# Two image layers: convolution with MLP, then convolution with selective scan

A Trainium2 kernel in raw Bass, and a series of changes to it. Each change is traced through the code, then its result is given.

`layer0` runs a banded convolution, a normalisation and an MLP with a residual, and stores its result in DRAM; `layer1` convolves that result and runs a scan over seven bands of 448 pixels. In `layer1` each group of four images takes 84 steps, twelve per band, and every engine issues its own list of calls per step, ordered against the other engines' lists only by semaphore counts. During a band the engines also prepare the next: `project`, `keep_xd`, `split`, `delta_rows`, `softplus` and `sum_delta` build the step sizes. In a group's last band, PE's `back` also transposes the next group's 21 runs and ACT's `silus` moves them into `xs`. The transposes rotate over four PSUM banks, `back_banks = ps_prep + ps_front`, and share the two `ps_prep` banks with `project` and `delta_rows`.

## The inputs

The reference program's inputs, by name, type and shape:

~~~text
x: float32 [32, 96, 56, 56]
L0_conv_conv_w: float32 [96, 1, 7, 7]
L0_conv_conv_b: float32 [96]
L0_conv_ln_g: float32 [96]
L0_conv_ln_b: float32 [96]
L0_conv_w1: float32 [96, 384]
L0_conv_b1: float32 [384]
L0_conv_w2: float32 [384, 96]
L0_conv_b2: float32 [96]
L0_conv_layer_scale: float32 [96, 1, 1]
L1_conv_conv_w: float32 [96, 1, 5, 5]
L1_conv_conv_b: float32 [96]
L1_conv_x_proj_w: float32 [14, 96]
L1_conv_dt_w: float32 [96, 6]
L1_conv_dt_b: float32 [96]
L1_conv_A_logs: float32 [96, 4]
L1_conv_Ds: float32 [96]
~~~

## The kernel

This version passes the check below. Parts that the changes do not touch are left out, as marked.

~~~python
from contextlib import ExitStack
import numpy as np
import concourse.bass as bass
from concourse import mybir
F32 = mybir.dt.float32
F32R = mybir.dt.float32r
ALU = mybir.AluOpType
ACT = mybir.ActivationFunctionType
AX_X = mybir.AxisListType.X
ds = bass.ds
IMAGES, C, H, W = 32, 96, 56, 56
L = H * W
GI = 4
GROUPS = IMAGES // GI
ROWS = 2
TOK = ROWS * W
IMG_BLK = H // ROWS
BLOCKS = GI * IMG_BLK
BLKS = 4
BT = BLKS * TOK
BANDS = L // BT
UNITS = GI * BANDS
BANK = 512
CQ = 4
QUNITS = C // CQ
TW = 4
# ... lines 27 to 33 left out
FF = 4 * C
FT = FF // 128
FS = 2
LN_EPS = 1e-5
CHUNK = 7
CHUNKS = BLOCKS // CHUNK
# ... lines 40 to 44 left out
CB = 32
CBS = C // CB
# ... lines 47 to 49 left out
HALVES = 2
SLABS = 3
AHEAD = 5
ZSTEPS = 4
U_SLOTS = 4
U_AHEAD = U_SLOTS - 1
B_AHEAD = U_AHEAD + 1
DA_SLOTS = 4
N, R = 4, 6
EPS = 1e-9
TILES = GI * C // 128
STEPS = TILES * N
XB = 32
DT0 = 4 * GI
XD = N * XB
assert GI == N and DT0 + 2 * R <= XB
def window_copy(win, ps_stage, n):
    i, part = n // TURNS1, n % TURNS1
    a, z = part * TW, min((part + 1) * TW, NWIN1)
    return (win[:, :, i, a:z].rearrange("p c w -> p w c"),
            ps_stage[n % 2][0:WIN1, 0:(z - a) * C].rearrange("p (w c) -> p w c", c=C))
def layer0(nc, groups, x, t1, consts, x1):
    xrow = x.rearrange("b c h w -> (b c) (h w)")
    ximg = x.rearrange("b c h w -> (b c) h w")
    with ExitStack() as ctx:
        def sb(name, shape, dt=F32):
            return ctx.enter_context(nc.sbuf_tensor(name, shape, dt))
        def pb(name):
            return ctx.enter_context(nc.psum_tensor(name, [128, BANK], F32))
        def sem(name):
            return ctx.enter_context(nc.semaphore(name))
# ... lines 81 to 160 left out
        def staged(k):
            return conv[0:C, :, :].rearrange("p b c -> p (b c)")[:, (k - 1) * L:k * L]
        BORDERS = 4
        TURNS = GI * TURNS1
        TURN = {BANDS * (i - 1) + 3 + k: i * TURNS1 + 2 * k for i in range(1, GI) for k in range(TURNS1 // 2)}
        PREPARED = 5
        last = groups - 1
        @block.sync
        def _(sp):
# ... lines 170 to 179 left out
            def load_image(f, i):
                sp.dma_start(xpad[:, PAD1:PAD1 + H, PAD1:PAD1 + W],
                             ximg[ds((f * GI + i) * C, C), :, :]).then_inc(xpad_ready, 16)
            def load_taps(q):
                slot = q % SLOTS1
                sp.dma_start(taps[slot][:, :, :, :], t1[q]).then_inc(taps_ready[slot], 16)
            def load_xres(f, u):
                sp.dma_start(xres[u % 2][:, :],
                             xrow[ds((f * GI + u // BANDS) * C, C), (u % BANDS) * BT:(u % BANDS + 1) * BT]
                             ).then_inc(xres_ready[u % 2], 16)
            sp.dma_start(*loads[0]).then_inc(ident_in, 16)
# ... lines 191 to 201 left out
            def group(g, more):
# ... lines 203 to 205 left out
                for q in range(QUNITS):
                    if more or q + SLOTS1 < QUNITS:
                        sp.wait_ge(conv_done, g * QUNITS + q + 1)
                        load_taps((q + SLOTS1) % QUNITS)
                for u in range(UNITS):
                    if more and (u == 0 or u % BANDS == BANDS - 1) and (u + 1) // BANDS + 1 < GI:
                        i = (u + 1) // BANDS + 1
                        sp.wait_ge(win_turned, (g + 1) * TURNS + TURNS1 * i)
                        load_image(g + 1, i)
                    sp.wait_ge(x1_done, g * UNITS + u + 1)
                    sp.dma_start(x1[ds((g * GI + u // BANDS) * C, C), (u % BANDS) * BT:(u % BANDS + 1) * BT],
                                 x1o[u % 2][:, :]).then_inc(x1_stored[u % 2], 16)
                    if u + 2 < UNITS:
# ... lines 219 to 233 left out
            def rstd(g, c):
                pool.wait_ge(ln_var_ready, g * CHUNKS + c + 1)
                nc.gpsimd.tensor_tensor(ln_rstd[c % 2][:, :], ln_var[c % 2][:, :], minus_half[:, :],
                                        ALU.pow).then_inc(rstd_ready, 1)
            def h_low_part(g, u):
                pool.wait_ge(h_high_ready, (g * UNITS + u) * FS + 2)
                nc.gpsimd.tensor_tensor(h_low[u % 2][:, 1, :], act_h[u % 2][:, 1, :], h_high[u % 2][:, 1, :],
                                        ALU.subtract).then_inc(h_low_ready[1], 1)
            def group(g):
                rstd(g, 0)
                rstd(g, 1)
                for u in range(UNITS):
                    h_low_part(g, u)
                    for c, step in ln_at[u]:
                        if step == 4:
                            rstd(g, c)
# ... lines 250 to 252 left out
        def _(dve):
# ... lines 254 to 274 left out
            def keep_windows(f, n):
                dve.wait_ge(win_turned, f * TURNS + n + 1)
                nc.vector.tensor_copy(*window_copy(win, ps_stage, n)).then_inc(win_kept_dve, 1)
            def channel_sums(g, k):
                dve.wait_ge(conv_kept, g * QUNITS + 2 * k + 2)
                nc.vector.tensor_reduce(ln_part[:, :, k], conv[:, :, 2 * k * CQ:(2 * k + 2) * CQ], AX_X,
                                        ALU.add).then_inc(ln_part_ready, 1)
            def ln(g, c, step):
# ... lines 283 to 300 left out
                elif step == 4:
                    dve.wait_ge(ln_ss_ready, n)
                    nc.vector.tensor_scalar(ln_var[k][:, :], ln_ss[k][:, :], 1.0 / C, LN_EPS, ALU.mult,
                                            ALU.add).then_inc(ln_var_ready, 1)
                else:
                    dve.wait_ge(rstd_ready, n)
                    nc.vector.tensor_tensor(blocks, blocks, ln_rstd[k][:, :].unsqueeze(2).broadcast_to(wide),
                                            ALU.mult).then_inc(ln_scaled, 1)
            def normed(g, u):
                dve.wait_ge(hn_high_ready, g * UNITS + u + 1)
                nc.vector.tensor_tensor(hn_low[u % 2][:, :], ps_back[u % 2][0:C, 0:BT], hn_high[u % 2][:, :],
                                        ALU.subtract).then_inc(hn_ready, 1)
            def residual(g, u):
                dve.wait_ge(down_done, g * UNITS + u + 1)
                dve.wait_ge(xres_ready[u % 2], (g * (UNITS // 2) + u // 2 + 1) * 16)
                dve.wait_ge(x1_stored[u % 2], (g * (UNITS // 2) + u // 2 + 1) * 16)
                nc.vector.scalar_tensor_tensor(x1o[u % 2][:, :], ps_down[0:C, 0:BT], b2[:, 0:1],
                                               xres[u % 2][:, :], ALU.add, ALU.add).then_inc(x1_done, 1)
            def h_low_part(g, u):
                dve.wait_ge(h_high_ready, (g * UNITS + u) * FS + 1)
                nc.vector.tensor_tensor(h_low[u % 2][:, 0, :], act_h[u % 2][:, 0, :], h_high[u % 2][:, 0, :],
                                        ALU.subtract).then_inc(h_low_ready[0], 1)
            def group(g, more):
                for q in range(QUNITS):
                    dve.wait_ge(conv_done, g * QUNITS + q + 1)
                    nc.vector.tensor_tensor(
# ... lines 327 to 329 left out
                        ALU.add).then_inc(conv_kept, 1)
                    if q > 0 and q % 2 == 0:
                        channel_sums(g, q // 2 - 1)
                channel_sums(g, QUNITS // 2 - 1)
# ... lines 334 to 343 left out
                for u in range(UNITS):
                    if u + 1 < UNITS:
                        normed(g, u + 1)
                    if more and u in TURN:
                        keep_windows(g + 1, TURN[u])
                    for c, step in ln_at[u]:
# ... lines 350 to 358 left out
            for n in range(0, TURNS, 2):
                keep_windows(0, n)
                k = n // TURNS1 + 1
                if n == k * TURNS1 - 2 and k < GI:
                    dve.wait_ge(staged_in, 16 * (GI - 1))
                    dve.wait_ge(win_turned, k * TURNS1)
# ... lines 365 to 372 left out
        def _(act):
            def keep_windows(f, n):
                act.wait_ge(win_turned, f * TURNS + n + 1)
                nc.scalar.activation(*window_copy(win, ps_stage, n), ACT.Copy).then_inc(win_kept_act, 1)
            def square(g, c):
                act.wait_ge(ln_centred, g * CHUNKS + c + 1)
                nc.scalar.activation(sq[c % 2][:, :, :], conv[:, c * CHUNK:(c + 1) * CHUNK, :],
                                     ACT.Square).then_inc(sq_ready, 1)
            def hn_high_part(g, u):
                act.wait_ge(back_done, g * UNITS + u + 1)
                nc.scalar.activation(hn_high[u % 2][:, :], ps_back[u % 2][0:C, 0:BT],
                                     ACT.Copy).then_inc(hn_high_ready, 1)
            def gelu(g, u):
                if u >= 2:
                    act.wait_ge(down_done, g * UNITS + u - 1)
                for t in range(FT):
                    act.wait_ge(up_done, (g * UNITS + u) * FT + t + 1)
                    nc.scalar.activation(act_h[u % 2][:, t, :], ps_up[t][:, 0:BT], ACT.Gelu,
                                         bias=b1[:, t:t + 1]).then_inc(gelu_done, 1)
            def h_high_part(g, u, t):
                act.wait_ge(gelu_done, (g * UNITS + u) * FT + t + 1)
                nc.scalar.activation(h_high[u % 2][:, t, :], act_h[u % 2][:, t, :], ACT.Copy).then_inc(h_high_ready, 1)
            def group(g, more):
# ... lines 396 to 405 left out
                for u in range(UNITS):
                    gelu(g, u)
                    if more and u == 0:
                        keep_windows(g + 1, 7)
                    if u + 1 < UNITS:
                        hn_high_part(g, u + 1)
                    for t in range(FS):
                        h_high_part(g, u, t)
                    if more and u in TURN:
                        keep_windows(g + 1, TURN[u] + 1)
                    for c in range(2, CHUNKS):
# ... lines 417 to 426 left out
        def _(pe):
            def turn_windows(f, first, n):
                i, part = n // TURNS1, n % TURNS1
                if part == 0:
                    pe.wait_ge(xpad_ready, (f * GI + i + 1) * 16)
                if n >= 2:
                    pe.wait_ge((win_kept_dve, win_kept_act)[n % 2], f * (TURNS // 2) + n // 2)
                elif not first:
                    pe.wait_ge(conv_kept, f * QUNITS)
                pixels = xpad[:, :, :].rearrange("p r w -> p (r w)")
# ... lines 437 to 455 left out
            def back(g, u):
                pe.wait_ge(ln_scaled, g * CHUNKS + (u * BLKS + BLKS - 1) // CHUNK + 1)
                if u >= 2:
                    pe.wait_ge(hn_ready, g * UNITS + u - 1)
                for j in range(BLKS):
                    mm = nc.tensor.transpose(ps_back[u % 2][0:C, j * TOK:(j + 1) * TOK],
                                             conv[:, u * BLKS + j, :], ident[0:TOK, 0:TOK])
                mm.then_inc(back_done, 1)
# ... lines 464 to 490 left out
            def group(g, more):
# ... lines 492 to 499 left out
                for u in range(UNITS):
                    up(g, u)
                    if more and u == 0:
                        for n in (6, 7):
                            turn_windows(g + 1, False, n)
                    if u + 1 < UNITS:
                        back(g, u + 1)
                    if more and u in TURN:
                        turn_windows(g + 1, False, TURN[u])
                        turn_windows(g + 1, False, TURN[u] + 1)
# ... lines 510 to 525 left out
def layer1(nc, groups, x1, t2, consts, out):
    x1img = x1.rearrange("r (h w) -> r h w", h=H)
    with ExitStack() as ctx:
        def sb(name, shape, dt=F32):
            return ctx.enter_context(nc.sbuf_tensor(name, shape, dt))
        def pb(name):
            return ctx.enter_context(nc.psum_tensor(name, [128, BANK], F32))
        def sem(name):
            return ctx.enter_context(nc.semaphore(name))
# ... lines 535 to 577 left out
        back_done = sem("back2_done")
        xs_kept = sem("xs_kept")
        xd_done = sem("xd_done")
        xd_ready = sem("xd_ready")
# ... lines 582 to 586 left out
        xpad_zero = sem("x1pad_zero")
        z_step = sem("z_step")
        delta_ready = sem("delta_ready")
        dxs_ready = sem("dxs_ready")
        d_a_ready = sem("d_a_ready")
        b_ready = sem("b_ready")
        c_ready = sem("c_ready")
        clamp_done = sem("clamp_done")
        q_done = sem("q_done")
        u_done = sem("u_done")
        gated = sem("gated")
        b_kept = sem("b_kept")
        h_done = sem("h_done")
        hc_done = sem("hc_done")
        q_kept = sem("q_kept")
        h_kept = sem("h_kept")
        y_done = sem("y_done")
        y_kept = sem("y_kept")
        y_stored = [sem(f"y_stored{i}") for i in range(2)]
        block = ctx.enter_context(nc.Block())
        last = groups - 1
        CONSTS = 16 * 8
        BORDERS = 4
        PREPARED = 2 + TILES + 3
        S = BANDS * STEPS
        RUNS = BANDS * TILES
        FRONT = CBS * (GI * TURNS2 + CB // CQ)
        turns = [[("turn", cb, i, p) for i in range(GI) for p in range(TURNS2)] for cb in range(CBS)]
        units = list(turns[0])
        assert len(turns[0]) == CB // CQ
        for cb in range(CBS):
            for cu in range(CB // CQ):
                units.append(("conv", cb, cu, 0))
                if cb + 1 < CBS:
                    units.append(turns[cb + 1][cu])
        pieces = [(i, piece) for i in range(FRONT) for piece in range(1 if units[i][0] == "turn" else HALVES)]
        assert len(pieces) <= S - STEPS
        last_piece = {i: s for s, (i, _) in enumerate(pieces)}
        step_of = [s for s, (i, piece) in enumerate(pieces) if piece == 0]
        turn_unit = [units.index(("turn", k // GI, k % GI, TURNS2 - 1)) for k in range(CBS * GI)]
        conv_unit = [units.index(("conv", k // (CB // CQ), k % (CB // CQ), 0)) for k in range(QUNITS)]
        back_at = {0: range(0, 4), 1: range(4, 6), 8: range(6, 10), 9: range(10, 14), 11: range(14, 21)}
        silu_at = {1: (0, 6), 9: (6, 14), 11: (14, 21)}
        back_banks = ps_prep + ps_front
        PROJECT_AT = (0, 1, 2)
        XD_AT = 3
        SPLIT_AT = 4
        DELTA_AT = [(4,6,8)] * (BANDS - 1) + [(4, 5, 6)]
        Z_AT = [(5,7,9)] * (BANDS - 1) + [(5, 6, 7)]
        SUM_AT = (7, 9, 11)
        def parts_slot(b):
            return 2 if b == 0 else b % 2
        def next_band(g, b):
            return (g, b + 1) if b + 1 < BANDS else (g + 1, 0)
        @block.sync
        def _(sp):
            sp.dma_start(ident[:, :], consts["ident"]).then_inc(ident_in, 16)
            small = [(xproj[:, :, :], consts["xproj"]),
                     (xs[:, 0, 0:2 * TILES * 128], consts["sel"]),
                     (xs[:, 1, 0:TILES * 128], consts["dtw"]),
                     (ds_col[:, :], consts["ds"]), (dt_bias[:, :], consts["dt_bias"]),
                     (conv_bias[:, :], consts["cb2"]), (low_rows[:, :], consts["low_rows"]),
                     (a_neg[:, :, :], consts["a_logs"])]
            def load_slab(f, first, k):
                if k >= SLABS:
                    sp.wait_ge(front_done, f * FRONT + turn_unit[k - SLABS] + 1)
                elif not first:
                    sp.wait_ge(front_done, (f - 1) * FRONT + turn_unit[k - SLABS] + 1)
                rows = slice(CB * (k % SLABS), CB * (k % SLABS) + CB)
                sp.dma_start(xpad[rows, PAD2:PAD2 + H, PAD2:PAD2 + W],
                             x1img[ds((f * GI + k % GI) * C + CB * (k // GI), CB), :, :]
                             ).then_inc(slab_ready[k % SLABS], 16)
            def load_taps(f, first, k):
                if k >= SLOTS2:
                    sp.wait_ge(front_done, f * FRONT + conv_unit[k - SLOTS2] + 1)
                elif not first:
                    sp.wait_ge(front_done, (f - 1) * FRONT + conv_unit[k - SLOTS2] + 1)
                sp.dma_start(taps[k % SLOTS2][:, :, :, :], t2[k]).then_inc(taps_ready[k % SLOTS2], 16)
            loads = [(load_slab, k, turn_unit[k] - TURNS2 + 1) for k in range(CBS * GI)]
            loads += [(load_taps, k, conv_unit[k]) for k in range(QUNITS)]
            loads.sort(key=lambda load: load[2])
            sp.wait_ge(xpad_zero, BORDERS)
            for n, (load, k, _) in enumerate(loads):
                if n == SLABS:
                    for dst, src in small:
                        sp.dma_start(dst, src).then_inc(consts_in, 16)
                load(0, True, k)
            def store(g, r):
                b, t = r // TILES, r % TILES
                sp.wait_ge(y_kept, g * RUNS + r + 2)
                sp.dma_start(out[ds(g * GI * C + t * 128, 128), b * BT:(b + 1) * BT],
                             y[r % 2][:, :]).then_inc(y_stored[r % 2], 16)
            def first_slabs(f):
                for load, k, _ in loads[:SLABS]:
                    load(f, False, k)
            def group(g, ahead):
                todo = loads[SLABS:] if ahead else []
                for s in range(S):
                    if ahead == 2 and s == S - 2 * STEPS:
                        first_slabs(g + 2)
                    while todo and step_of[todo[0][2]] <= s + AHEAD:
                        load, k, _ = todo.pop(0)
                        load(g + 1, False, k)
                    if s >= N + 2 and (s - N - 2) % N == 0:
                        store(g, (s - N - 2) // N)
                store(g, RUNS - 1)
            if last:
                first_slabs(1)
# ... lines 695 to 700 left out
            for p in range(2):
                sp.wait_ge(y_stored[p], (groups * ((RUNS + 1 - p) // 2) + 1) * 16)
        @block.gpsimd
        def _(pool):
# ... lines 705 to 711 left out
            def add(o, a, b):
                return nc.gpsimd.tensor_tensor(o, a, b, ALU.add)
            def split(f, b):
                pool.wait_ge(xd_ready, (f * BANDS + b + 1) * 2)
                nc.gpsimd.tensor_tensor(parts[parts_slot(b)][:, :], xd[:, :], high[:, :],
                                        ALU.subtract).then_inc(parts_ready, 1)
            def sum_delta(f, b, t, first=False):
                pool.wait_ge(z_step, (f * RUNS + b * TILES + t + 1) * ZSTEPS)
                if not first:
                    pool.wait_ge(d_a_ready, (f * BANDS + b - 1) * STEPS + (t + 1) * N)
                    pool.wait_ge(u_done, (f * BANDS + b - 1) * STEPS + (t + 1) * N)
                add(delta[:, t, :], z_pos[:, t, :], z_log[:, t, :]).then_inc(delta_ready, 1)
            def times_x(f, b, t):
                pool.wait_ge(delta_ready, f * RUNS + b * TILES + t + 1)
                nc.gpsimd.tensor_tensor(dxs[:, t, :], delta[:, t, :], xs[:, t, b * BT:(b + 1) * BT],
                                        ALU.mult).then_inc(dxs_ready, 1)
            def times_b(g, s):
                pool.wait_ge(b_kept, g * S + s + 1)
                pool.wait_ge(h_kept, g * S + s - U_SLOTS + 1 + STEPS)
                if s % N == 0:
                    pool.wait_ge(dxs_ready, g * RUNS + s // N + 1)
                nc.gpsimd.tensor_tensor(u[s % U_SLOTS][:, :], dxs[:, s % STEPS // N, :], b_rows[s % 2][:, :],
                                        ALU.mult).then_inc(u_done, 1)
            def group(g, more):
                for s in range(S):
                    b, j = s // STEPS, s % STEPS
                    f, fb = next_band(g, b)
                    prepare = more or b + 1 < BANDS
                    pool.wait_ge(q_done, g * S + s + 1)
                    q_from = q[s % 2][:, BT - 1:BT] if b + 1 < BANDS else q_first[:, 0:1]
                    add(q_last[:, j:j + 1], q_from, zeros[:, 0:1]).then_inc(q_kept, 1)
                    if prepare and j == SPLIT_AT:
                        split(f, fb)
                    if prepare and j in SUM_AT:
                        sum_delta(f, fb, SUM_AT.index(j))
                    if prepare and j - 1 in SUM_AT:
                        times_x(f, fb, SUM_AT.index(j - 1))
                    pool.wait_ge(h_done, g * S + s + 2)
                    h_from = u[s % U_SLOTS][:, BT - 1:BT] if b + 1 < BANDS else zeros[:, 0:1]
                    add(h_last[:, j:j + 1], h_from, zeros[:, 0:1]).then_inc(h_kept, 1)
                    if more or s + U_AHEAD < S:
                        times_b(g, s + U_AHEAD)
                    if prepare and j == STEPS - 1:
                        times_x(f, fb, TILES - 1)
            add(q_last[:, :], q_first[:, :], zeros[:, :]).then_inc(q_kept, STEPS)
# ... lines 757 to 784 left out
            def clamp(g, s):
                dve.wait_ge(d_a_ready, g * S + s + 1)
                nc.vector.tensor_scalar(d_a[s % DA_SLOTS][:, :], d_a[s % DA_SLOTS][:, :], float(np.float32(EPS)), None,
                                        ALU.max).then_inc(clamp_done, 1)
            def scan_q(g, s):
                j = s % STEPS
                dve.wait_ge(clamp_done, g * S + s + 1)
                dve.wait_ge(q_kept, g * S + s + STEPS - 1)
                nc.vector.tensor_tensor_scan(q[s % 2][:, :], d_a[s % DA_SLOTS][:, :],
                                             zeros[:, 0:1].broadcast_to([128, BT]), q_last[:, j:j + 1],
                                             ALU.mult, ALU.add).then_inc(q_done, 1)
            def gate(g, s):
                dve.wait_ge(q_done, g * S + s + 1)
                dve.wait_ge(u_done, g * S + s + 1)
                nc.vector.scalar_tensor_tensor(u[s % U_SLOTS][:, :], q[s % 2][:, :], 1.0, u[s % U_SLOTS][:, :],
                                               ALU.min, ALU.mult).then_inc(gated, 1)
            def scan_h(g, s):
                j = s % STEPS
                dve.wait_ge(gated, g * S + s + 1)
                dve.wait_ge(h_kept, g * S + s + STEPS - 1)
                nc.vector.tensor_tensor_scan(u[s % U_SLOTS][:, :], d_a[s % DA_SLOTS][:, :], u[s % U_SLOTS][:, :], h_last[:, j:j + 1],
                                             ALU.mult, ALU.add).then_inc(h_done, 1)
            def times_c(g, s):
                dve.wait_ge(h_done, g * S + s + 2)
                dve.wait_ge(c_ready, g * S + s + 1)
                nc.vector.tensor_tensor(hc[s % 2][:, :], u[s % U_SLOTS][:, :], ps_c[:, 0:BT], ALU.mult).then_inc(hc_done, 1)
# ... lines 811 to 825 left out
        def _(act):
            def keep_front(f, i):
                kind, cb, k, p = units[i]
                act.wait_ge(front_done, f * FRONT + i + 1)
                if kind == "turn":
                    src = ps_front[i % 2][0:WIN2, 0:TW2 * CB].rearrange("p (w c) -> p w c", c=CB)
                    dst = win[cb % 2][:, :, k, p * TW2:(p + 1) * TW2].rearrange("p c w -> p w c")
                else:
                    c0 = cb * CB + k * CQ
                    src = ps_front[i % 2][0:TOK, 0:CQ * BLOCKS].rearrange("p (c i b) -> p c i b", c=CQ, i=GI)
                    dst = conv[:, :, :].rearrange("p b (i c) -> p c i b", i=GI)[:, c0:c0 + CQ, :, :]
                nc.scalar.activation(dst, src, ACT.Copy).then_inc(front_kept, 1)
            def silus(f, lo, hi):
                act.preload_act_table_set("silu_and_others")
                for r in range(lo, hi):
                    b, t = r // TILES, r % TILES
                    act.wait_ge(back_done, f * RUNS + r + 1)
                    nc.scalar.activation(xs[:, t, b * BT:(b + 1) * BT], back_banks[r % 4][:, 0:BT], ACT.Silu,
                                         bias=conv_bias[:, t:t + 1]).then_inc(xs_kept, 1)
                act.preload_act_table_set("natural_log_exp_and_others")
            def keep_xd(f, b, first=False):
                act.wait_ge(xd_done, f * BANDS + b + 1)
                if not first:
                    act.wait_ge(parts_ready, f * BANDS + b)
                nc.scalar.activation(xd[:, :], ps_prep[0][:, 0:BT], ACT.Copy).then_inc(xd_ready, 1)
                nc.scalar.activation(high[:, :], ps_prep[0][:, 0:BT], ACT.Identity,
                                     scale=low_rows[:, 0:1]).then_inc(xd_ready, 1)
            def softplus(f, b, t, late, first=False):
                n = (f * RUNS + b * TILES + t) * ZSTEPS
                bias = dt_bias[:, t:t + 1]
                if late:
                    act.wait_ge(z_step, n + 3)
                    nc.scalar.activation(z_log[:, t, :], z_log[:, t, :], ACT.Ln, bias=1.0).then_inc(z_step, 1)
                    return
                act.wait_ge(z_done, f * RUNS + b * TILES + t + 1)
                if not first:
                    act.wait_ge(delta_ready, f * RUNS + (b - 1) * TILES + t + 1)
                src = ps_prep[(1 + t) % 2][:, 0:BT]
                nc.scalar.activation(z_log[:, t, :], src, ACT.Abs, bias=bias).then_inc(z_step, 1)
                nc.scalar.activation(z_pos[:, t, :], src, ACT.Relu, bias=bias).then_inc(z_step, 1)
                act.wait_ge(z_step, n + 2)
                nc.scalar.activation(z_log[:, t, :], z_log[:, t, :], ACT.Exp, scale=-1.0).then_inc(z_step, 1)
            def exp_a(g, s, first=False):
                b, t, n = s % S // STEPS, s % STEPS // N, s % N
                if n == 0:
                    act.wait_ge(delta_ready, g * RUNS + s // N + 1)
                if not first:
                    act.wait_ge(h_done, g * S + s - DA_SLOTS + 2)
                nc.scalar.activation(d_a[s % DA_SLOTS][:, :], delta[:, t, :], ACT.Exp,
                                     scale=a_neg[:, t, n:n + 1]).then_inc(d_a_ready, 1)
            def keep_b(g, s, first=False):
                act.wait_ge(b_ready, g * S + s + 1)
                if not first:
                    act.wait_ge(u_done, g * S + s - 1)
                nc.scalar.activation(b_rows[s % 2][:, :], ps_b[s % 2][:, 0:BT], ACT.Copy).then_inc(b_kept, 1)
            def keep_y(g, r):
                act.wait_ge(y_done, g * RUNS + r + 1)
                act.wait_ge(y_stored[r % 2], (g * ((RUNS + 1 - r % 2) // 2) + r // 2 + 1) * 16)
                nc.scalar.activation(y[r % 2][:, :], ps_y[:, 0:BT], ACT.Copy).then_inc(y_kept, 1)
            def group(g, more):
                for s in range(S):
                    b, j = s // STEPS, s % STEPS
                    f, fb = next_band(g, b)
                    ahead = s + DA_SLOTS - 1
                    if more or ahead < S:
                        exp_a(g, ahead)
                    if more and s - 1 in last_piece.values():
                        keep_front(g + 1, pieces[s - 1][0])
                    if s >= N + 1 and (s - N - 1) % N == 0:
                        keep_y(g, (s - N - 1) // N)
                    if more or s + B_AHEAD < S:
                        keep_b(g, s + B_AHEAD)
                    if more or b + 1 < BANDS:
                        if j == XD_AT + (b + 1 == BANDS):
                            keep_xd(f, fb)
                        if j - 1 in Z_AT[b]:
                            softplus(f, fb, Z_AT[b].index(j - 1), True)
                        if j in Z_AT[b]:
                            softplus(f, fb, Z_AT[b].index(j), False)
                    if more and b + 1 == BANDS and j in silu_at:
                        silus(f, *silu_at[j])
                keep_y(g, RUNS - 1)
            act.preload_act_table_set("natural_log_exp_and_others")
            act.wait_ge(consts_in, CONSTS)
            nc.scalar.activation(a_neg[:, :, :], a_neg[:, :, :], ACT.Exp).then_inc(a_ready, 1)
            for i in range(FRONT):
                keep_front(0, i)
            act.wait_ge(prepared, PREPARED)
            silus(0, 0, RUNS)
            keep_xd(0, 0, True)
            for t in range(TILES):
                softplus(0, 0, t, False, True)
                softplus(0, 0, t, True, True)
            for s in range(DA_SLOTS - 1):
                exp_a(0, s, True)
            for s in range(B_AHEAD):
                keep_b(0, s, s < 2)
            if last:
                with act.Fori(0, last) as g:
                    group(g, True)
            group(last, False)
        @block.tensor
        def _(pe):
            def front_waits(f, i, first=False):
                kind, cb, k, p = units[i]
                if i < 2 and not first:
                    pe.wait_ge(xs_kept, f * RUNS)
                if kind == "turn":
                    slab = cb * GI + k
                    pe.wait_ge(slab_ready[slab % SLABS], (f * (CBS * GI // SLABS) + slab // SLABS + 1) * 16)
                    if i >= 2:
                        pe.wait_ge(front_kept, f * FRONT + i - 1)
                else:
                    n = cb * (CB // CQ) + k
                    pe.wait_ge(taps_ready[n % SLOTS2], (f * (QUNITS // SLOTS2) + n // SLOTS2 + 1) * 16)
                    pe.wait_ge(front_kept, f * FRONT + (i if k == 0 else i - 1))
            def front(i, piece):
                kind, cb, k, p = units[i]
                if kind == "turn":
                    slab = cb * GI + k
                    rows = slice(CB * (slab % SLABS), CB * (slab % SLABS) + CB)
                    pixels = xpad[rows, :, :].rearrange("p r w -> p (r w)")
                    for w in range(TW2):
                        mm = nc.tensor.transpose(ps_front[i % 2][0:WIN2, w * CB:(w + 1) * CB],
                                                 pixels[:, (p * TW2 + w) * WIN2:(p * TW2 + w + 1) * WIN2],
                                                 ident[rows, rows])
                else:
                    n = cb * (CB // CQ) + k
                    for c in range(piece * CQ // HALVES, (piece + 1) * CQ // HALVES):
                        for w in range(KT2):
                            mm = nc.tensor.matmul(
                                ps_front[i % 2][0:TOK, c * BLOCKS:(c + 1) * BLOCKS],
                                taps[n % SLOTS2][:, c, w, :],
                                win[cb % 2][:, k * CQ + c, :, w:w + IMG_BLK],
                                start=(w == 0), stop=(w == KT2 - 1))
                if kind == "turn" or piece == HALVES - 1:
                    mm.then_inc(front_done, 1)
            def back(f, r, first=False):
                b, t = r // TILES, r % TILES
                if r == 0:
                    pe.wait_ge(front_kept, (f + 1) * FRONT)
                if r == 0 and not first:
                    pe.wait_ge(z_step, (f * RUNS - 1) * ZSTEPS + 2)
                if r in (8, 9) and not first:
                    pe.wait_ge(z_step, (f * RUNS + r - 7) * ZSTEPS + 2)
                if r >= 4:
                    pe.wait_ge(xs_kept, f * RUNS + r - 3)
                for j in range(BLKS):
                    mm = nc.tensor.transpose(back_banks[r % 4][:, j * TOK:(j + 1) * TOK],
                                             conv[:, b * BLKS + j, t * 128:(t + 1) * 128], ident[0:TOK, 0:TOK])
                mm.then_inc(back_done, 1)
            def project(f, b, t, first=False):
                if t == 0 and b < 2:
                    pe.wait_ge(xs_kept, f * RUNS + (RUNS if b or first else silu_at[1][1]))
                if t == 0 and b > 0:
                    pe.wait_ge(z_step, (f * RUNS + (b - 1) * TILES + 1) * ZSTEPS + 2)
                mm = nc.tensor.matmul(ps_prep[0][:, 0:BT], xproj[:, t, :], xs[:, t, b * BT:(b + 1) * BT],
                                      start=(t == 0), stop=(t == TILES - 1))
                if t == TILES - 1:
                    mm.then_inc(xd_done, 1)
            def delta_rows(f, b, t):
                if t == 0:
                    pe.wait_ge(parts_ready, f * BANDS + b + 1)
                else:
                    pe.wait_ge(z_step, (f * RUNS + b * TILES + t - 1) * ZSTEPS + 2)
                bank = ps_prep[(1 + t) % 2]
                for part in range(2):
                    mm = nc.tensor.matmul(bank[:, 0:BT], dtw[part][:, t, :], parts[parts_slot(b)][:, :],
                                          start=(part == 0), stop=(part == 1))
                mm.then_inc(z_done, 1)
            def spread(bank, which, s):
                b, t, n = s // STEPS, s % STEPS // N, s % N
                rows = slice(n * XB, (n + 1) * XB)
                return nc.tensor.matmul(bank[:, 0:BT], sel[rows, which, t, :], parts[parts_slot(b)][rows, :],
                                        start=True, stop=True)
            def spread_b(g, s, first=False):
                if s % STEPS == 0:
                    pe.wait_ge(parts_ready, g * BANDS + s // STEPS + 1)
                if not first:
                    pe.wait_ge(b_kept, g * S + s - 1)
                spread(ps_b[s % 2], 0, s % S).then_inc(b_ready, 1)
            def spread_c(g, s, first=False):
                if not first:
                    pe.wait_ge(hc_done, g * S + s)
                spread(ps_c, 1, s).then_inc(c_ready, 1)
            def add_y(g, s):
                b, t, n = s // STEPS, s % STEPS // N, s % N
                r = b * TILES + t
                if n == 0:
                    pe.wait_ge(y_kept, g * RUNS + r + 1)
                    nc.tensor.matmul(ps_y[:, 0:BT], skip[:, t, :], xs[:, t, b * BT:(b + 1) * BT],
                                     start=True, stop=False)
                pe.wait_ge(hc_done, g * S + s + 1)
                mm = nc.tensor.matmul(ps_y[:, 0:BT], ident[:, :], hc[s % 2][:, :],
                                      start=False, stop=(n == N - 1))
                if n == N - 1:
                    mm.then_inc(y_done, 1)
            def group(g, more):
                for s in range(S):
                    b, j = s // STEPS, s % STEPS
                    f, fb = next_band(g, b)
                    if more and s < len(pieces) and pieces[s][1] == 0:
                        front_waits(g + 1, pieces[s][0])
                    spread_c(g, s)
                    if more or s + B_AHEAD < S:
                        spread_b(g, s + B_AHEAD)
                    if more and s < len(pieces):
                        front(*pieces[s])
                    if s > 0:
                        add_y(g, s - 1)
                    if b + 1 < BANDS:
                        if j in PROJECT_AT:
                            project(f, fb, PROJECT_AT.index(j))
                    elif more:
                        if j == XD_AT:
                            for t in range(TILES):
                                project(f, fb, t)
                        for r in back_at.get(j, ()):
                            back(f, r)
                    if (more or b + 1 < BANDS) and j in DELTA_AT[b]:
                        delta_rows(f, fb, DELTA_AT[b].index(j))
                add_y(g, S - 1)
            pe.wait_ge(ident_in, 16)
            for i, piece in pieces:
                if piece == 0:
                    front_waits(0, i, True)
                front(i, piece)
            pe.wait_ge(prepared, PREPARED)
            for r in range(RUNS):
                back(0, r, True)
            for t in range(TILES):
                project(0, 0, t, True)
            for t in range(TILES):
                delta_rows(0, 0, t)
            for s in range(B_AHEAD):
                spread_b(0, s, s < 2)
            if last:
                with pe.Fori(0, last) as g:
                    group(g, True)
            group(last, False)
def banded(w, k):
    cols = W + k - 1
    kt = (ROWS + k - 1) // ROWS
    t = np.zeros((C, kt * ROWS, cols, ROWS, W), np.float32)
    for o in range(ROWS):
        for j in range(W):
            t[:, o:o + k, j:j + k, o, j] = w
    t = t.reshape(QUNITS, CQ, kt, ROWS * cols, TOK).transpose(0, 3, 1, 2, 4)
    return np.ascontiguousarray(t)
def lay_out(i):
    def rows(a):
        a = np.tile(a, (GI,) + (1,) * (a.ndim - 1))
        return np.ascontiguousarray(a.reshape((TILES, 128) + a.shape[1:]).swapaxes(0, 1))
    image, channel = np.divmod(np.arange(TILES * 128).reshape(TILES, 128), C)
    xproj = np.zeros((128, TILES, XD), np.float32)
# ... lines 1081 to 1108 left out
def program(nc, groups, a, out):
    x1 = nc.dram_tensor("x1_dram", (IMAGES * C, L), F32, kind="Internal").ap()
    layer0(nc, groups, a["x"], a["t1"], a, x1)
    layer1(nc, groups, x1, a["t2"], a, out)
def kernel(**inputs):
    import concourse.bacc as bacc
    from concourse.bass_utils import run_bass_kernel_spmd
    nc = bacc.Bacc("TRN2", target_bir_lowering=False, num_devices=1)
    arrays = {name: np.ascontiguousarray(a) for name, a in lay_out({k: np.asarray(v) for k, v in inputs.items()}).items()}
    a = {name: nc.dram_tensor(f"in_{name}_dram", v.shape, mybir.dt.from_np(v.dtype), kind="ExternalInput").ap()
         for name, v in arrays.items()}
    out = nc.dram_tensor("out_dram", (IMAGES * C, L), F32, kind="ExternalOutput").ap()
    program(nc, GROUPS, a, out)
    r = run_bass_kernel_spmd(nc, [{f"in_{name}_dram": v for name, v in arrays.items()}], core_ids=[0])
    return r.results[0]["out_dram"].reshape(IMAGES, C, H, W)
~~~

## The check

Each version is built for the chip and then run in the instruction-level simulator with its race detector on. The run must end, and the outputs must be finite and agree with the reference within bounds. A version can fail by a data race (a PSUM bank conflict among them), a semaphore race, a deadlock, NaN or inf, wrong values, a read of memory that it has not written, or a refusal by the build. The simulator fills memory that was never written with NaN and refuses most reads of bytes that still belong to an earlier tile.

## Change 1, to the kernel above

~~~diff
--- before.py
+++ after.py
@@ -625,8 +625,8 @@
         step_of = [s for s, (i, piece) in enumerate(pieces) if piece == 0]
         turn_unit = [units.index(("turn", k // GI, k % GI, TURNS2 - 1)) for k in range(CBS * GI)]
         conv_unit = [units.index(("conv", k // (CB // CQ), k % (CB // CQ), 0)) for k in range(QUNITS)]
-        back_at = {0: range(0, 4), 1: range(4, 6), 8: range(6, 10), 9: range(10, 14), 11: range(14, 21)}
-        silu_at = {1: (0, 6), 9: (6, 14), 11: (14, 21)}
+        back_at = {0: range(0, 3), 8: range(3, 7), 9: range(7, 12), 11: range(12, 21)}
+        silu_at = {0: (0, 3), 9: (3, 12), 11: (12, 21)}
         back_banks = ps_prep + ps_front
         PROJECT_AT = (0, 1, 2)
         XD_AT = 3
@@ -966,8 +966,8 @@
                     pe.wait_ge(front_kept, (f + 1) * FRONT)
                 if r == 0 and not first:
                     pe.wait_ge(z_step, (f * RUNS - 1) * ZSTEPS + 2)
-                if r in (8, 9) and not first:
-                    pe.wait_ge(z_step, (f * RUNS + r - 7) * ZSTEPS + 2)
+                if r in (4, 5) and not first:
+                    pe.wait_ge(z_step, (f * RUNS + r - 3) * ZSTEPS + 2)
                 if r >= 4:
                     pe.wait_ge(xs_kept, f * RUNS + r - 3)
                 for j in range(BLKS):
@@ -976,7 +976,7 @@
                 mm.then_inc(back_done, 1)
             def project(f, b, t, first=False):
                 if t == 0 and b < 2:
-                    pe.wait_ge(xs_kept, f * RUNS + (RUNS if b or first else silu_at[1][1]))
+                    pe.wait_ge(xs_kept, f * RUNS + (RUNS if b or first else TILES))
                 if t == 0 and b > 0:
                     pe.wait_ge(z_step, (f * RUNS + (b - 1) * TILES + 1) * ZSTEPS + 2)
                 mm = nc.tensor.matmul(ps_prep[0][:, 0:BT], xproj[:, t, :], xs[:, t, b * BT:(b + 1) * BT],
~~~

The change regroups the `back` and `silus` calls of a group's last band, has `back` wait on `z_step` at r 4 and 5 instead of 8 and 9, and lowers `project`'s `xs_kept` count to `TILES`. Two things are to be checked: whether each `ps_prep` bank has been read before `back`, `project` or `delta_rows` overwrites it, and whether every `back_done` count `silus` waits for is reachable.

`back_banks[r % 4]` puts r 0 and 4 in `ps_prep[0]`, r 1 and 5 in `ps_prep[1]`. Count `z_step` above 84f, `xs_kept` and `back_done` above 21f. r 0 waits for band 6's last `Relu`. `project` waits for `xs_kept` 3, so r 0 to 2 are read. `delta_rows` waits for `parts_ready`, which follows `keep_xd`, then for `z_step` 2 and 6. r 4 waits for 6 and r 5 for 10, the `Relu` of t = 1 and 2 on those banks. From r 8, `xs_kept` r - 3 is the read of r - 4. Every overwrite is ordered.

`softplus` reaches 6 and 10 at ACT's steps 6 and 7, without PE's step 8. The `silus` call at step 9 takes r 3 to 11, which need at most 8, r 7 of that call. At step 11, r 12 to 15 need at most 12, given at step 9; r 16 to 20 need 13 to 17, given inside the call. `keep_b`, ahead of each call, needs from PE only the `spread_b` that PE issues before `back`. Every `back_done` count is reached.

Verdict: it passes the check.

Result: the version passed the check.

## Change 2, on top of change 1

~~~diff
--- before.py
+++ after.py
@@ -631,8 +631,8 @@
         PROJECT_AT = (0, 1, 2)
         XD_AT = 3
         SPLIT_AT = 4
-        DELTA_AT = [(4,6,8)] * (BANDS - 1) + [(4, 5, 6)]
-        Z_AT = [(5,7,9)] * (BANDS - 1) + [(5, 6, 7)]
+        DELTA_AT = [(4,6,8)] * (BANDS - 1) + [(5, 6, 7)]
+        Z_AT = [(5,7,9)] * (BANDS - 1) + [(6, 7, 8)]
         SUM_AT = (7, 9, 11)
         def parts_slot(b):
             return 2 if b == 0 else b % 2
@@ -896,7 +896,7 @@
                     if more or s + B_AHEAD < S:
                         keep_b(g, s + B_AHEAD)
                     if more or b + 1 < BANDS:
-                        if j == XD_AT + (b + 1 == BANDS):
+                        if j == XD_AT:
                             keep_xd(f, fb)
                         if j - 1 in Z_AT[b]:
                             softplus(f, fb, Z_AT[b].index(j - 1), True)
@@ -1037,7 +1037,7 @@
                         if j in PROJECT_AT:
                             project(f, fb, PROJECT_AT.index(j))
                     elif more:
-                        if j == XD_AT:
+                        if j == XD_AT - 1:
                             for t in range(TILES):
                                 project(f, fb, t)
                         for r in back_at.get(j, ()):
~~~

In a group's last band, the change issues `project` and `keep_xd` one step earlier, and `delta_rows` and `softplus` one step later. Two things are to be checked: whether the `z_step` counts awaited by `back` at r 4 and 5 are reached without ACT first needing those transposes, and whether `z_step` and `delta_ready` still reach `sum_delta` and `exp_a` without a circular wait.

Counted above 84f, `z_step` rises by 4 per tile: `Abs`, `Relu`, `Exp` and, one step later, `Ln`. In PE's step 8, r 4 waits for 6 and r 5 for 10. ACT starts `softplus` for t = 0, 1, 2 at steps 6, 7 and 8, so 6 comes at step 7 and 10 at step 8. Those calls need `delta_rows` of PE's steps 5, 6 and 7. `keep_b` at ACT's step 8 needs the `spread_b` that stands before `back` in PE's step 8. `silus` asks for r 3 only at step 9, so neither count depends on these transposes.

`sum_delta` runs on Pool at steps 7, 9 and 11 and waits for `z_step` 4, 8 and 12; the `Ln` increments come at ACT's steps 7, 8 and 9. At step 7 `keep_b` asks Pool for `u_done` 82 above 84g, the `times_b` of Pool's step 6. `exp_a` first needs the new `delta_ready` at step 9, for s + 3 = 84, and Pool's step 7 gives it. `project` at PE's step 2 waits for `xs_kept` 3 above 21f, which ACT's step 0 gives, so `keep_xd` at ACT's step 3 gets its `xd_done`. No wait closes a circle.

Verdict: it passes the check.

Result: the version passed the check.

## Change 3, on top of change 1

~~~diff
--- before.py
+++ after.py
@@ -625,14 +625,14 @@
         step_of = [s for s, (i, piece) in enumerate(pieces) if piece == 0]
         turn_unit = [units.index(("turn", k // GI, k % GI, TURNS2 - 1)) for k in range(CBS * GI)]
         conv_unit = [units.index(("conv", k // (CB // CQ), k % (CB // CQ), 0)) for k in range(QUNITS)]
-        back_at = {0: range(0, 3), 8: range(3, 7), 9: range(7, 12), 11: range(12, 21)}
-        silu_at = {0: (0, 3), 9: (3, 12), 11: (12, 21)}
+        back_at = {0: range(0, 3), 7: range(3, 7), 8: range(7, 11), 9: range(11, 15), 11: range(15, 21)}
+        silu_at = {0: (0, 3), 8: (3, 10), 10: (10, 16), 11: (16, 21)}
         back_banks = ps_prep + ps_front
         PROJECT_AT = (0, 1, 2)
         XD_AT = 3
         SPLIT_AT = 4
-        DELTA_AT = [(4,6,8)] * (BANDS - 1) + [(4, 5, 6)]
-        Z_AT = [(5,7,9)] * (BANDS - 1) + [(5, 6, 7)]
+        DELTA_AT = [(4, 6, 8)] * (BANDS - 1) + [(4, 5, 6)]
+        Z_AT = [(5, 7, 9)] * (BANDS - 1) + [(5, 6, 7)]
         SUM_AT = (7, 9, 11)
         def parts_slot(b):
             return 2 if b == 0 else b % 2
@@ -896,7 +896,7 @@
                     if more or s + B_AHEAD < S:
                         keep_b(g, s + B_AHEAD)
                     if more or b + 1 < BANDS:
-                        if j == XD_AT + (b + 1 == BANDS):
+                        if j == XD_AT:
                             keep_xd(f, fb)
                         if j - 1 in Z_AT[b]:
                             softplus(f, fb, Z_AT[b].index(j - 1), True)
~~~

The change spreads the last band's `back` calls over steps 0, 7, 8, 9 and 11 and its `silus` over steps 0, 8, 10 and 11, and moves `keep_xd` to step 3. Two things are to be checked: whether `keep_xd` gets `xd_done` from the `project` calls of its own step, and whether each `xs_kept` count in `back` is reachable before ACT needs PE's next step.

In PE's step 3, `spread_b` waits for a `b_kept` that ACT gives at step 1, and `project` waits for `xs_kept` 3 above 21f, which `silus` gives at ACT's step 0. ACT's own `b_ready` at step 3 comes from that `spread_b`. Nothing ACT issues after `keep_xd` is needed, so `xd_done` arrives.

From r 4 on, `back` waits for `xs_kept` r - 3 above 21f. At step 8, r 7 to 10 need 4 to 7, and `silus` (3, 10) in ACT's step 8 gives counts up to 10. At step 9 PE issues r 11 to 14, which need 8, 9, 10 and 11. Count 11 is the Silu of r 10, and it belongs to `10: (10, 16)`, ACT's step 10.

PE therefore stops at r 14 in step 9. In step 10 ACT must pass `keep_b` for s = 86 before it reaches `silus`. That wait on `b_ready` is for `spread_b` of s = 86, which PE issues in its step 10. PE waits for ACT's step 10 and ACT for PE's step 10: the circle is closed.

Verdict: it deadlocks.

Result: the version deadlocked.

~~~text
DeadlockException: Deadlock detected!
simulate(): machine quiescent with 17 timeline(s) still parked — deadlock:
  Core 0: PE waits for ACT, ACT waits for PE.
  The program has branches, so an instruction said to be still to come may never run.
  Core 0: PE is stuck at I-15884 (Matmult, kernel.py:974): xs_kept (Sem156) is 31 and must be >= 32. ACT I-12184 (Activation, kernel.py:843) adds 1 on each pass of its loop, and ACT is stuck in that loop at I-12372; 20 more instructions would add to it.
  Core 0: ACT is stuck at I-12372 (EventSemaphore, just before kernel.py:880): b_ready (Sem169) is 86 and must be >= 87. PE I-13983 (Matmult, kernel.py:999) adds 1 on eac
~~~

## Change 4, to the kernel above

~~~diff
--- before.py
+++ after.py
@@ -966,8 +966,8 @@
                     pe.wait_ge(front_kept, (f + 1) * FRONT)
                 if r == 0 and not first:
                     pe.wait_ge(z_step, (f * RUNS - 1) * ZSTEPS + 2)
-                if r in (8, 9) and not first:
-                    pe.wait_ge(z_step, (f * RUNS + r - 7) * ZSTEPS + 2)
+                if r in (4, 5) and not first:
+                    pe.wait_ge(z_step, (f * RUNS + r - 3) * ZSTEPS + 2)
                 if r >= 4:
                     pe.wait_ge(xs_kept, f * RUNS + r - 3)
                 for j in range(BLKS):
~~~

The change moves the `z_step` wait in `back` from r 8 and 9 to r 4 and 5, lowers the awaited count's offset to match, and leaves `back_at` and `silu_at` alone. Two things are to be checked: whether the `z_step` counts awaited at r 4 and 5 are reachable from where PE then stands, and whether `softplus` has read `ps_prep` before r 8 and 9 overwrite it.

`back_at` issues r 4 and 5 in PE's step 1. Counted above 84f, the new waits ask for `z_step` 6 at r 4 and 10 at r 5. The first increments above 84f are those of `softplus` for the next group's band 0, and `Z_AT` places them at ACT's steps 5, 6 and 7. Count 6 takes all four of t = 0 and `Abs` and `Relu` of t = 1, which read what `delta_rows` writes in PE's steps 4 and 5.

PE stops at r 4 in step 1. ACT in its step 1 runs `silus(f, 0, 6)`: r 0 to 3 are there from PE's step 0, but r 4 waits for `back_done` 5 above 21f, which only the stopped transposes raise. ACT cannot leave step 1 to reach `softplus`, and PE cannot reach `delta_rows`. Each waits for the other.

At r 8 and 9 the banks are `ps_prep[0]` and `ps_prep[1]`, last read by `softplus` for t = 1 and 2. Counts 6 and 10 cover exactly those reads, and PE would hold them before step 8, so this place has no race. PE never gets there.

Verdict: it deadlocks.

Result: the version deadlocked.

~~~text
DeadlockException: Deadlock detected!
simulate(): machine quiescent with 8 timeline(s) still parked — deadlock:
  Core 0: ACT waits for PE, PE waits for ACT.
  The program has branches, so an instruction said to be still to come may never run.
  Core 0: ACT is stuck at I-12215 (Activation, kernel.py:843): back2_done (Sem155) is 25 and must be >= 26. PE I-15682 (Matmult, kernel.py:974) adds 1 on each pass of its loop, and PE is stuck in that loop at I-15712; 20 more instructions would add to it.
  Core 0: PE is stuck at I-15712 (EventSemaphore, just before kernel.py:974): z_step (Sem165) is 84 and must be >= 90. ACT I-11093 (Activation, kernel.py:864) adds 1 on each pass of its loop, and ACT is stuck in that loop at I-12215; 155 more instructions would add to it.
[cut]
~~~

## Change 5, on top of change 1

~~~diff
--- before.py
+++ after.py
@@ -625,8 +625,8 @@
         step_of = [s for s, (i, piece) in enumerate(pieces) if piece == 0]
         turn_unit = [units.index(("turn", k // GI, k % GI, TURNS2 - 1)) for k in range(CBS * GI)]
         conv_unit = [units.index(("conv", k // (CB // CQ), k % (CB // CQ), 0)) for k in range(QUNITS)]
-        back_at = {0: range(0, 3), 8: range(3, 7), 9: range(7, 12), 11: range(12, 21)}
-        silu_at = {0: (0, 3), 9: (3, 12), 11: (12, 21)}
+        back_at = {0: range(0, TILES), 8: range(TILES, TILES + 4), 9: range(TILES + 4, 12), 11: range(12, RUNS)}
+        silu_at = {0: (0, TILES), 9: (TILES, 12), 11: (12, RUNS)}
         back_banks = ps_prep + ps_front
         PROJECT_AT = (0, 1, 2)
         XD_AT = 3
@@ -896,7 +896,7 @@
                     if more or s + B_AHEAD < S:
                         keep_b(g, s + B_AHEAD)
                     if more or b + 1 < BANDS:
-                        if j == XD_AT + (b + 1 == BANDS):
+                        if j == XD_AT:
                             keep_xd(f, fb)
                         if j - 1 in Z_AT[b]:
                             softplus(f, fb, Z_AT[b].index(j - 1), True)
@@ -1037,7 +1037,7 @@
                         if j in PROJECT_AT:
                             project(f, fb, PROJECT_AT.index(j))
                     elif more:
-                        if j == XD_AT:
+                        if j == XD_AT - 1:
                             for t in range(TILES):
                                 project(f, fb, t)
                         for r in back_at.get(j, ()):
~~~

The change writes bounds in `back_at` and `silu_at` through `TILES` and `RUNS`, and issues the last band's `project` at step 2 and its `keep_xd` at step 3. Two things are to be checked: whether `silus` has filled `xs` and finished with `ps_prep[0]` before `project` uses them, and whether `keep_xd` finds `xd_done` reachable and `xd` and `high` already consumed by `split`.

`TILES` is 3 and `RUNS` is 21, so both tables hold the same numbers as in the version it starts from. PE's step 0 issues r 0, 1 and 2; by `r % 4` only r 0 lies in `ps_prep[0]`. `silus` (0, 3) in ACT's step 0 reads them, writes the three tiles of band 0 in `xs` and adds 3 to `xs_kept`. `project` at step 2 waits for `f * RUNS` + 3 before its first matmul, and it multiplies just those tiles. The next transpose into `ps_prep[0]`, r 4, comes at step 8.

In PE's step 2, `spread_b` waits for a `b_kept` from ACT's step 0, `xs_kept` also comes from there, and `hc_done` is for s = 73. Nothing from ACT's step 3 is needed, so `xd_done` 7f + 1 is reachable. `keep_xd` also waits for `parts_ready` 7f. Each `split` adds one, and the last of those 7f belongs to band 6, issued during band 5. It reads `xd` and `high` in one instruction, so both are consumed before the rewrite.

Verdict: it passes the check.

Result: the version passed the check.

## Change 6, to the kernel above

~~~diff
--- before.py
+++ after.py
@@ -896,7 +896,7 @@
                     if more or s + B_AHEAD < S:
                         keep_b(g, s + B_AHEAD)
                     if more or b + 1 < BANDS:
-                        if j == XD_AT + (b + 1 == BANDS):
+                        if j == XD_AT:
                             keep_xd(f, fb)
                         if j - 1 in Z_AT[b]:
                             softplus(f, fb, Z_AT[b].index(j - 1), True)
~~~

The change makes ACT issue `keep_xd` at step 3 in every band, where the last band had it at step 4. Two things are to be checked: whether PE can reach the last `project` of its own step 3 and raise `xd_done` without anything ACT issues after `keep_xd`, and whether `split` has finished reading `xd` and `high` before `keep_xd` rewrites them.

PE's step 3 of the last band is s = 75. `spread_c` and `add_y` wait for `hc_done` 75 above 84g, the product of s = 74. `spread_b` waits for `b_kept` 78 above 84g, which `keep_b` raises in ACT's step 1. `add_y` handles s = 74, where n is 2, so it has no `y_kept` wait. `project` then waits for `xs_kept` 6 above 21f, given by `silus` (0, 6) in ACT's step 1. All that PE asks of ACT there was issued before `keep_xd`. ACT's `keep_b` at step 3 needs the `spread_b` that PE issues before `project`. So `xd_done` 7f + 1 arrives.

`keep_xd` with b = 0 waits for `parts_ready` 7f. Every `split` adds one when its single subtraction of `high` from `xd` is complete, and the last of these 7f is band 6's, at `SPLIT_AT` in band 5. Both buffers are therefore free. The next `split`, at Pool's step 4, waits for `xd_ready` 14f + 2, both activations of this `keep_xd`, so it reads the new contents.

Verdict: it passes the check.

Result: the version passed the check.
